# Earlier x preparation: block schedule, startup order, and a split of the even-field copies between two engines

A Trainium2 kernel in raw Bass, reviewed for correctness before it was run.

## The reference

~~~python
import numpy as np
import jax
import jax.numpy as jnp
def _softmax(x, axis=-1):
    return jax.nn.softmax(x, axis=axis)
def _gelu(x):
    return jax.nn.gelu(x, approximate=True)
def _silu(x):
    return jax.nn.silu(x)
def _sigmoid(x):
    return jax.nn.sigmoid(x)
def _layernorm(x, axis=-1, eps=1e-05):
    m = jnp.mean(x, axis=axis, keepdims=True)
    v = jnp.var(x, axis=axis, keepdims=True)
    return (x - m) / jnp.sqrt(v + eps)
def _scatter_add(tgt, idx, src, axis=0):
    return tgt.at[idx].add(src)
def _segment_sum(src, seg, n):
    return jax.ops.segment_sum(src, seg, n)
kernel_name = 'mk_dlrm_tower_d1_rec_r8_578936'
def setup_inputs(seed: int=0):
    np.random.seed(seed)
    _w = jnp.asarray
    def _rec_inputs():
        import jax
        import jax.numpy as jnp
        _tk = jax.random.key(seed)
        dense_ctx = jax.random.normal(jax.random.fold_in(_tk, 190), (1024, 16), jnp.float32)
        ids = jnp.stack([jax.random.randint(jax.random.fold_in(_tk, 200 + f), (1024,), 0, v, jnp.int32) for f, v in enumerate([1250, 125000, 12500, 12500, 1250, 1000, 1000, 125000, 1000, 125000, 12500, 1250, 1250, 1250, 1000, 12500, 1000, 1250, 1250, 1250, 1000, 1250, 1000, 1000, 12500, 1000, 1250, 12500, 1000, 1250, 1000, 1000])], axis=1)
        tbl_0 = 0.05 * jax.random.normal(jax.random.fold_in(_tk, 500 + 0), (1250, 64), jnp.float32)
        tbl_1 = 0.05 * jax.random.normal(jax.random.fold_in(_tk, 500 + 1), (125000, 64), jnp.float32)
        tbl_2 = 0.05 * jax.random.normal(jax.random.fold_in(_tk, 500 + 2), (12500, 64), jnp.float32)
        tbl_3 = 0.05 * jax.random.normal(jax.random.fold_in(_tk, 500 + 3), (12500, 64), jnp.float32)
        tbl_4 = 0.05 * jax.random.normal(jax.random.fold_in(_tk, 500 + 4), (1250, 64), jnp.float32)
        tbl_5 = 0.05 * jax.random.normal(jax.random.fold_in(_tk, 500 + 5), (1000, 64), jnp.float32)
        tbl_6 = 0.05 * jax.random.normal(jax.random.fold_in(_tk, 500 + 6), (1000, 64), jnp.float32)
        tbl_7 = 0.05 * jax.random.normal(jax.random.fold_in(_tk, 500 + 7), (125000, 64), jnp.float32)
        tbl_8 = 0.05 * jax.random.normal(jax.random.fold_in(_tk, 500 + 8), (1000, 64), jnp.float32)
        tbl_9 = 0.05 * jax.random.normal(jax.random.fold_in(_tk, 500 + 9), (125000, 64), jnp.float32)
        tbl_10 = 0.05 * jax.random.normal(jax.random.fold_in(_tk, 500 + 10), (12500, 64), jnp.float32)
        tbl_11 = 0.05 * jax.random.normal(jax.random.fold_in(_tk, 500 + 11), (1250, 64), jnp.float32)
        tbl_12 = 0.05 * jax.random.normal(jax.random.fold_in(_tk, 500 + 12), (1250, 64), jnp.float32)
        tbl_13 = 0.05 * jax.random.normal(jax.random.fold_in(_tk, 500 + 13), (1250, 64), jnp.float32)
        tbl_14 = 0.05 * jax.random.normal(jax.random.fold_in(_tk, 500 + 14), (1000, 64), jnp.float32)
        tbl_15 = 0.05 * jax.random.normal(jax.random.fold_in(_tk, 500 + 15), (12500, 64), jnp.float32)
        tbl_16 = 0.05 * jax.random.normal(jax.random.fold_in(_tk, 500 + 16), (1000, 64), jnp.float32)
        tbl_17 = 0.05 * jax.random.normal(jax.random.fold_in(_tk, 500 + 17), (1250, 64), jnp.float32)
        tbl_18 = 0.05 * jax.random.normal(jax.random.fold_in(_tk, 500 + 18), (1250, 64), jnp.float32)
        tbl_19 = 0.05 * jax.random.normal(jax.random.fold_in(_tk, 500 + 19), (1250, 64), jnp.float32)
        tbl_20 = 0.05 * jax.random.normal(jax.random.fold_in(_tk, 500 + 20), (1000, 64), jnp.float32)
        tbl_21 = 0.05 * jax.random.normal(jax.random.fold_in(_tk, 500 + 21), (1250, 64), jnp.float32)
        tbl_22 = 0.05 * jax.random.normal(jax.random.fold_in(_tk, 500 + 22), (1000, 64), jnp.float32)
        tbl_23 = 0.05 * jax.random.normal(jax.random.fold_in(_tk, 500 + 23), (1000, 64), jnp.float32)
        tbl_24 = 0.05 * jax.random.normal(jax.random.fold_in(_tk, 500 + 24), (12500, 64), jnp.float32)
        tbl_25 = 0.05 * jax.random.normal(jax.random.fold_in(_tk, 500 + 25), (1000, 64), jnp.float32)
        tbl_26 = 0.05 * jax.random.normal(jax.random.fold_in(_tk, 500 + 26), (1250, 64), jnp.float32)
        tbl_27 = 0.05 * jax.random.normal(jax.random.fold_in(_tk, 500 + 27), (12500, 64), jnp.float32)
        tbl_28 = 0.05 * jax.random.normal(jax.random.fold_in(_tk, 500 + 28), (1000, 64), jnp.float32)
        tbl_29 = 0.05 * jax.random.normal(jax.random.fold_in(_tk, 500 + 29), (1250, 64), jnp.float32)
        tbl_30 = 0.05 * jax.random.normal(jax.random.fold_in(_tk, 500 + 30), (1000, 64), jnp.float32)
        tbl_31 = 0.05 * jax.random.normal(jax.random.fold_in(_tk, 500 + 31), (1000, 64), jnp.float32)
        _rk = jax.random.fold_in(_tk, 7)
        W_top1 = 0.0606339 * jax.random.normal(jax.random.fold_in(_tk, 801), (272, 512), jnp.float32)
        W_top2 = 0.0441942 * jax.random.normal(jax.random.fold_in(_tk, 802), (512, 256), jnp.float32)
        W_top3 = 0.0625 * jax.random.normal(jax.random.fold_in(_tk, 803), (256, 1), jnp.float32)
        b_top1 = jnp.zeros((512,), jnp.float32)
        b_top2 = jnp.zeros((256,), jnp.float32)
        return (dense_ctx, ids, tbl_0, tbl_1, tbl_2, tbl_3, tbl_4, tbl_5, tbl_6, tbl_7, tbl_8, tbl_9, tbl_10, tbl_11, tbl_12, tbl_13, tbl_14, tbl_15, tbl_16, tbl_17, tbl_18, tbl_19, tbl_20, tbl_21, tbl_22, tbl_23, tbl_24, tbl_25, tbl_26, tbl_27, tbl_28, tbl_29, tbl_30, tbl_31, W_top1, b_top1, W_top2, b_top2, W_top3)
    dense_ctx, ids, tbl_0, tbl_1, tbl_2, tbl_3, tbl_4, tbl_5, tbl_6, tbl_7, tbl_8, tbl_9, tbl_10, tbl_11, tbl_12, tbl_13, tbl_14, tbl_15, tbl_16, tbl_17, tbl_18, tbl_19, tbl_20, tbl_21, tbl_22, tbl_23, tbl_24, tbl_25, tbl_26, tbl_27, tbl_28, tbl_29, tbl_30, tbl_31, W_top1, b_top1, W_top2, b_top2, W_top3 = _rec_inputs()
    def _L0_rec_setup():
        import jax, jax.numpy as jnp
        import numpy as np
        EMB_DIM = 64
        NUM_FIELDS = 32
        NUM_PAIRS = NUM_FIELDS * (NUM_FIELDS - 1) // 2
        D1 = 256
        BATCH = 256
        key = jax.random.key(seed)
        k1, k2, k3 = jax.random.split(key, 3)
        feat_emb = jax.random.normal(k1, (BATCH, NUM_FIELDS, EMB_DIM), dtype=jnp.float32)
        lim_k = float(np.sqrt(6.0 / (EMB_DIM + EMB_DIM)))
        kernel = jax.random.uniform(k2, (EMB_DIM, NUM_PAIRS, EMB_DIM), minval=-lim_k, maxval=lim_k, dtype=jnp.float32)
        lim_w = float(np.sqrt(6.0 / (NUM_PAIRS + D1)))
        W = jax.random.uniform(k3, (D1, NUM_PAIRS), minval=-lim_w, maxval=lim_w, dtype=jnp.float32)
        b = jnp.zeros((D1,), dtype=jnp.float32)
        return {'feat_emb': feat_emb, 'kernel': kernel, 'W': W, 'b': b}
    _L0_rec_all = _L0_rec_setup()
    _L0_rec_in = {k: v for k, v in _L0_rec_all.items() if k in ('kernel', 'W', 'b')}
    del _L0_rec_all
    return {'dense_ctx': dense_ctx, 'ids': ids, 'tbl_0': tbl_0, 'tbl_1': tbl_1, 'tbl_2': tbl_2, 'tbl_3': tbl_3, 'tbl_4': tbl_4, 'tbl_5': tbl_5, 'tbl_6': tbl_6, 'tbl_7': tbl_7, 'tbl_8': tbl_8, 'tbl_9': tbl_9, 'tbl_10': tbl_10, 'tbl_11': tbl_11, 'tbl_12': tbl_12, 'tbl_13': tbl_13, 'tbl_14': tbl_14, 'tbl_15': tbl_15, 'tbl_16': tbl_16, 'tbl_17': tbl_17, 'tbl_18': tbl_18, 'tbl_19': tbl_19, 'tbl_20': tbl_20, 'tbl_21': tbl_21, 'tbl_22': tbl_22, 'tbl_23': tbl_23, 'tbl_24': tbl_24, 'tbl_25': tbl_25, 'tbl_26': tbl_26, 'tbl_27': tbl_27, 'tbl_28': tbl_28, 'tbl_29': tbl_29, 'tbl_30': tbl_30, 'tbl_31': tbl_31, 'W_top1': W_top1, 'b_top1': b_top1, 'W_top2': W_top2, 'b_top2': b_top2, 'W_top3': W_top3, 'L0_rec_kernel': _L0_rec_in['kernel'], 'L0_rec_W': _L0_rec_in['W'], 'L0_rec_b': _L0_rec_in['b']}
def reference(dense_ctx, ids, tbl_0, tbl_1, tbl_2, tbl_3, tbl_4, tbl_5, tbl_6, tbl_7, tbl_8, tbl_9, tbl_10, tbl_11, tbl_12, tbl_13, tbl_14, tbl_15, tbl_16, tbl_17, tbl_18, tbl_19, tbl_20, tbl_21, tbl_22, tbl_23, tbl_24, tbl_25, tbl_26, tbl_27, tbl_28, tbl_29, tbl_30, tbl_31, W_top1, b_top1, W_top2, b_top2, W_top3, L0_rec_kernel, L0_rec_W, L0_rec_b):
    import jax
    import jax.numpy as jnp
    def _L0_rec_ref(feat_emb, kernel, W, b):
        import jax, jax.numpy as jnp
        import numpy as np
        EMB_DIM = 64
        NUM_FIELDS = 32
        NUM_PAIRS = NUM_FIELDS * (NUM_FIELDS - 1) // 2
        D1 = 256
        BATCH = 256
        num_fields = feat_emb.shape[1]
        rows, cols = np.triu_indices(num_fields, k=1)
        p = feat_emb[:, rows, :]
        q = feat_emb[:, cols, :]
        pij = jnp.einsum('bpe,dpe,bpd->bp', p, kernel, q)
        return pij @ W.T + b
    e = jnp.stack([tbl_0[ids[:, 0]], tbl_1[ids[:, 1]], tbl_2[ids[:, 2]], tbl_3[ids[:, 3]], tbl_4[ids[:, 4]], tbl_5[ids[:, 5]], tbl_6[ids[:, 6]], tbl_7[ids[:, 7]], tbl_8[ids[:, 8]], tbl_9[ids[:, 9]], tbl_10[ids[:, 10]], tbl_11[ids[:, 11]], tbl_12[ids[:, 12]], tbl_13[ids[:, 13]], tbl_14[ids[:, 14]], tbl_15[ids[:, 15]], tbl_16[ids[:, 16]], tbl_17[ids[:, 17]], tbl_18[ids[:, 18]], tbl_19[ids[:, 19]], tbl_20[ids[:, 20]], tbl_21[ids[:, 21]], tbl_22[ids[:, 22]], tbl_23[ids[:, 23]], tbl_24[ids[:, 24]], tbl_25[ids[:, 25]], tbl_26[ids[:, 26]], tbl_27[ids[:, 27]], tbl_28[ids[:, 28]], tbl_29[ids[:, 29]], tbl_30[ids[:, 30]], tbl_31[ids[:, 31]]], axis=1)
    z = _L0_rec_ref(e, L0_rec_kernel, L0_rec_W, L0_rec_b)
    z = z.reshape(z.shape[0], -1)
    h = jnp.concatenate([z, dense_ctx], axis=1)
    h = jnp.maximum(h @ W_top1 + b_top1, 0.0)
    h = jnp.maximum(h @ W_top2 + b_top2, 0.0)
    y = h @ W_top3
    return y
_drawn_inputs = setup_inputs
def setup_inputs(seed=0):
    import zlib
    import numpy as np
    out = dict(_drawn_inputs(seed))
    spreads = {'b_top1': (0.0, 0.1), 'b_top2': (0.0, 0.1), 'L0_rec_b': (0.0, 0.1)}
    factors = {'tbl_0': 3.415,
     'tbl_1': 3.217,
     'tbl_2': 3.405,
     'tbl_3': 3.231,
     'tbl_4': 3.594,
     'tbl_5': 3.265,
     'tbl_6': 3.116,
     'tbl_7': 3.077,
     'tbl_8': 3.344,
     'tbl_9': 2.946,
     'tbl_10': 3.409,
     'tbl_11': 3.097,
     'tbl_12': 3.148,
     'tbl_13': 3.492,
     'tbl_14': 3.197,
     'tbl_15': 3.256,
     'tbl_16': 3.382,
     'tbl_17': 3.08,
     'tbl_18': 3.412,
     'tbl_19': 2.936,
     'tbl_20': 3.023,
     'tbl_21': 3.476,
     'tbl_22': 3.531,
     'tbl_23': 3.113,
     'tbl_24': 3.219,
     'tbl_25': 3.124,
     'tbl_26': 3.24,
     'tbl_27': 3.385,
     'tbl_28': 3.569,
     'tbl_29': 3.36,
     'tbl_30': 3.25,
     'tbl_31': 3.29}
    for name, (base, spread) in spreads.items():
        noise = np.random.default_rng([zlib.crc32(name.encode()), seed]).standard_normal(out[name].shape)
        drawn = base * np.exp(spread * noise) if base else spread * noise
        out[name] = jnp.asarray(drawn.astype(out[name].dtype))
    for name, factor in factors.items():
        out[name] = (out[name] * factor).astype(out[name].dtype)
    return out
~~~

## The kernel before

This version passed the check below.

~~~python
import numpy as np
import concourse.bass as bass
from concourse import mybir
from contextlib import ExitStack
F32 = mybir.dt.float32
F32R = mybir.dt.float32r
I32 = mybir.dt.int32
ALU = mybir.AluOpType
ACT = mybir.ActivationFunctionType
FIELDS, DIM, BATCH, DENSE = 32, 64, 1024, 16
P = 128
ROWS = 512
PASSES = BATCH // ROWS
BT = ROWS // P
BLOCKS = FIELDS // 2
NBLOCKS = PASSES * BLOCKS
UNITS = BLOCKS * BLOCKS
STEPS = UNITS // 2
NSTEPS = PASSES * STEPS
QUADS = STEPS // 2
NQUADS = PASSES * QUADS
CHUNK = 16
CHUNKS = UNITS // CHUNK
QUAD_UNITS = 4
KSLOTS = 8
BUFS = 3
AHEAD = 2
K_AHEAD = 3
XSLOTS = 6
Q_UNITS = 64
QUARTERS = UNITS // Q_UNITS
C_OUT, H1, H2 = 256, 512, 256
PAIR_ROWS = QUARTERS * P
def pass_units():
    units = []
    for n in range(BLOCKS):
        if n % 2:
            units += [(2 * n - 1, n - 1), (2 * n + 1, n)]
        for m in range(n):
            units += [(2 * n + 1, m), (2 * n, m)]
    return units
PASS_UNITS = pass_units()
def unit_pairs(unit):
    j, m = unit
    return [(i, j) if i < j else None for i in (2 * m, 2 * m + 1)]
def pij_row(w, half):
    q, v = w // Q_UNITS, w % Q_UNITS
    return P * q + 32 * (v % 4) + 2 * (v // 4) + half
def quad_block(k):
    units = PASS_UNITS[QUAD_UNITS * (k % QUADS):QUAD_UNITS * (k % QUADS + 1)]
    return k // QUADS * BLOCKS + max(j // 2 for j, _ in units)
def block_places():
    first, last = {}, {}
    for k in range(NQUADS):
        for j, _ in PASS_UNITS[QUAD_UNITS * (k % QUADS):QUAD_UNITS * (k % QUADS + 1)]:
            b = k // QUADS * BLOCKS + j // 2
            first.setdefault(b, k)
            last[b] = k
    places = {1: 0}
    for b in range(AHEAD, NBLOCKS):
        places[b] = places[b - 1] + 3
        if b < BLOCKS:
            places[b] = min(places[b], first[b - 1] + 1)
        if b >= XSLOTS:
            places[b] = max(places[b], last[b - XSLOTS] + 1)
        assert places[b] <= first[b]
    return {b: places[b] for b in range(AHEAD, NBLOCKS)}
BLOCK_PLACES = block_places()
assert len(set(BLOCK_PLACES.values())) == len(BLOCK_PLACES)
BLOCK_AT = {k: b for b, k in BLOCK_PLACES.items()}
STARTUP = [("k", 0), ("k", 1), ("x", 0), ("x", 1), ("k", 2)]
CHUNK_AT = {CHUNK // QUAD_UNITS * (c - K_AHEAD): c for c in range(K_AHEAD, CHUNKS)}
def build(nc, dense_t, ids, tables, w_pair, b_pair, w1, b1, w2, b2, w3, kraw, ident_in, sel_in, out):
    k_scratch = nc.dram_tensor("k_split", (CHUNKS, 2, 2, DIM, 1024), F32, kind="Internal").ap()
    ctx = ExitStack()
    with ctx:
        def sb(name, shape, dt=F32):
            return ctx.enter_context(nc.sbuf_tensor(name, shape, dt))
        def sem(name):
            return ctx.enter_context(nc.semaphore(name))
        xt = sb("xt", [P, NBLOCKS * ROWS])
        xr = sb("xr", [P, XSLOTS, 2, 2, ROWS], F32R)
        gathered = [sb(f"gathered{i}", [P, BT, P]) for i in range(2)]
        xsplit = [sb(f"xsplit{i}", [P, 2, ROWS], F32R) for i in range(2)]
        kslot = [sb(f"kslot{i}", [P, QUAD_UNITS, P], F32R) for i in range(KSLOTS)]
        ksplit = [sb(f"ksplit{i}", [P, 2, 1024]) for i in range(2)]
        prod = sb("prod", [P, 4, 2, ROWS])
        pij_sb = [sb(f"pij{p}", [P, QUARTERS, ROWS]) for p in range(PASSES)]
        w_eff = sb("w_eff", [P, QUARTERS, H1])
        b_eff = sb("b_eff", [P, H1 // P])
        b1_sb = sb("b1_sb", [P, H1 // P])
        bp_sb = sb("bp_sb", [P, C_OUT // P])
        ident = sb("ident", [P, P])
        sel = sb("sel", [P, 62])
        idx = sb("idx", [P, BATCH // P, FIELDS], I32)
        def part_of(start, rows, cols):
            return xt[0:rows, start:start + cols], start + cols
        second = BLOCKS * ROWS
        wp_sb, at = part_of(second, P, 2 * PAIR_ROWS)
        w1_sb, at = part_of(at, P, 2 * H1)
        wp_sb = wp_sb.rearrange("p (c n) -> p c n", c=2)
        w1_sb = w1_sb.rearrange("p (c n) -> p c n", c=2)
        assert at <= second + 4 * ROWS
        w1d_sb, at = part_of(0, DENSE, H1)
        w2_sb, at = part_of(at, P, 4 * H2)
        w2_sb = w2_sb.rearrange("p (c n) -> p c n", c=4)
        w3_sb, at = part_of(at, P, 2)
        b2_sb, at = part_of(at, P, 2)
        dense_sb, at = part_of(at, DENSE, BATCH)
        assert at <= second
        TOWER_LOADS = 5
        h1_sb = [xt[:, second + 4 * p * ROWS:second + 4 * (p + 1) * ROWS].rearrange("p (c n) -> p c n", c=4)
                 for p in range(PASSES)]
        h2_sb = [xt[:, second + (8 + 2 * p) * ROWS:second + (10 + 2 * p) * ROWS].rearrange("p (c n) -> p c n", c=2)
                 for p in range(PASSES)]
        y_sb = ksplit[0][0:1, 0, 0:BATCH]
        t_ps = ctx.enter_context(nc.psum_tensor("t_ps", [P, BUFS, 2, ROWS], F32))
        acc = ctx.enter_context(nc.psum_tensor("acc", [P, ROWS], F32))
        tp = ctx.enter_context(nc.psum_tensor("tp", [P, ROWS], F32))
        banks = [t_ps[:, i // 2, i % 2, :] for i in range(2 * BUFS)]
        consts_in = sem("consts_in")
        idx_in = sem("idx_in")
        w_in = sem("w_in")
        block_in = [sem(f"block_in{i}") for i in range(2)]
        transposed = sem("transposed")
        x_hi_done = sem("x_hi_done")
        x_lo_done = sem("x_lo_done")
        x_ready = sem("x_ready")
        kraw_in = [sem(f"kraw_in{i}") for i in range(2)]
        k_hi_done = sem("k_hi_done")
        k_lo_done = sem("k_lo_done")
        k_stored = [sem(f"k_stored{i}") for i in range(2)]
        kslot_in = [sem(f"kslot_in{i}") for i in range(KSLOTS)]
        t_ready = sem("t_ready")
        prod_ready = sem("prod_ready")
        summed = sem("summed")
        pij_ready = sem("pij_ready")
        w_eff_mm = sem("w_eff_mm")
        w_eff_done = sem("w_eff_done")
        tower_in = sem("tower_in")
        mm_done = sem("mm_done")
        act_done = sem("act_done")
        out_done = sem("out_done")
        block = ctx.enter_context(nc.Block())
        @block.sync
        def _(sp):
            def load_raw(c):
                sp.dma_start(ksplit[c % 2][:, 1, :], kraw[c, :, :]).then_inc(kraw_in[c % 2], 16)
            def store_split(c):
                sp.wait_ge(k_lo_done, c + 1)
                for a in range(2):
                    sp.dma_start(k_scratch[c, a, :, :, :].rearrange("s d x -> d s x"),
                                 ksplit[c % 2][64 * a:64 * a + 64, :, :]).then_inc(k_stored[c % 2], 16)
            def load_next_raw(c):
                sp.wait_ge(k_stored[c % 2], 32 * (c // 2 + 1))
                if c + 2 < CHUNKS:
                    load_raw(c + 2)
            def load_slot(k):
                c, v = k % QUADS * QUAD_UNITS // CHUNK, k * QUAD_UNITS % CHUNK
                src = k_scratch[c, v // 8, :, :, P * (v % 8):P * (v % 8 + QUAD_UNITS)]
                sp.dma_start(kslot[k % KSLOTS][:].rearrange("p u n -> p (u n)").bitcast(F32),
                             src.rearrange("s d x -> (s d) x")).then_inc(kslot_in[k % KSLOTS], 16)
            sp.dma_start(idx[:], ids.rearrange("(t p) f -> p t f", p=P)).then_inc(idx_in, 16)
            load_raw(0)
            load_raw(1)
            sp.dma_start(ident[:], ident_in).then_inc(consts_in, 16)
            sp.dma_start(sel[:], sel_in).then_inc(consts_in, 16)
            for dst, src in ((wp_sb, w_pair.rearrange("(c p) n -> p c n", p=P)),
                             (w1_sb, w1[0:C_OUT, :].rearrange("(c p) n -> p c n", p=P)),
                             (bp_sb[:], b_pair), (b1_sb[:], b1)):
                sp.dma_start(dst, src).then_inc(w_in, 16)
            for c in range(K_AHEAD):
                store_split(c)
                load_next_raw(c)
                if c < 2:
                    for k in range(CHUNK // QUAD_UNITS * c, CHUNK // QUAD_UNITS * (c + 1)):
                        load_slot(k)
            for k in range(NQUADS):
                if k in CHUNK_AT:
                    store_split(CHUNK_AT[k])
                if k - 2 in CHUNK_AT:
                    load_next_raw(CHUNK_AT[k - 2])
                if k + KSLOTS < NQUADS:
                    sp.wait_ge(t_ready, 2 * k + 2)
                    load_slot(k + KSLOTS)
                if k == QUADS + 4:
                    sp.wait_ge(prod_ready, STEPS)
                    for dst, src in ((w1d_sb, w1[C_OUT:C_OUT + DENSE, :]),
                                     (w2_sb, w2.rearrange("(c p) n -> p c n", p=P)),
                                     (w3_sb, w3), (b2_sb, b2), (dense_sb, dense_t)):
                        sp.dma_start(dst, src).then_inc(tower_in, 16)
            sp.wait_ge(act_done, PASSES * (4 + 2 + 1))
            sp.dma_start(out, y_sb).then_inc(out_done, 16)
            sp.wait_ge(out_done, 16)
        @block.gpsimd
        def _(pool):
            pool.wait_ge(idx_in, 16)
            for b in range(NBLOCKS):
                p, n = b // BLOCKS, b % BLOCKS
                if b >= 2:
                    pool.wait_ge(transposed, b - 1)
                for t in range(BT):
                    for half in range(2):
                        f = 2 * n + half
                        pool.indirect_dma_start(
                            out=gathered[b % 2][:, t, DIM * half:DIM * (half + 1)], out_offset=None,
                            in_=tables[f],
                            in_offset=bass.IndirectOffsetOnAxis(ap=idx[:, p * BT + t, f:f + 1], axis=0),
                        ).then_inc(block_in[b % 2], 16)
        @block.tensor
        def _(pe):
            def transpose_block(b):
                pe.wait_ge(block_in[b % 2], P * (b // 2 + 1))
                if b:
                    pe.wait_ge(x_hi_done, b)
                for t in range(BT):
                    mm = pe.transpose(tp[:, t * P:(t + 1) * P], gathered[b % 2][:, t, :], ident[:])
                mm.then_inc(transposed, 1)
            def fold_weights():
                pe.wait_ge(w_in, 64)
                for m in range(QUARTERS):
                    for c in range(2):
                        pe.matmul(banks[m], wp_sb[:, c, P * m:P * (m + 1)], w1_sb[:, c, :],
                                  start=(c == 0), stop=(c == 1))
                for m in range(H1 // P):
                    for c in range(2):
                        mm = pe.matmul(banks[4][:, m:m + 1], w1_sb[:, c, P * m:P * (m + 1)], bp_sb[:, c:c + 1],
                                       start=(c == 0), stop=(c == 1))
                mm.then_inc(w_eff_mm, 1)
            block_seen = [-1]
            def products(k):
                pe.wait_ge(kslot_in[k % KSLOTS], 16 * (k // KSLOTS + 1))
                for s in (2 * k, 2 * k + 1):
                    if s % 2 or s < 2 * BUFS:
                        if s >= BUFS:
                            pe.wait_ge(prod_ready, s - BUFS + 1)
                    for h in range(2):
                        w = 2 * s + h
                        j, m = PASS_UNITS[w % UNITS]
                        b = w // UNITS * BLOCKS + j // 2
                        if b > block_seen[0] or (quad_block(k) == b and j % 2 == 0):
                            pe.wait_ge(x_ready, 2 * b + (1 if j % 2 else 2))
                            block_seen[0] = max(b, block_seen[0])
                        for part in range(2):
                            mm = pe.matmul(t_ps[:, s % BUFS, h, :], kslot[k % KSLOTS][:, w % QUAD_UNITS, :],
                                           xr[:, b % XSLOTS, j % 2, part, :], start=(part == 0), stop=(part == 1))
                    mm.then_inc(t_ready, 1)
            def sum_over_e(k):
                c = k % (Q_UNITS // QUAD_UNITS)
                if k and c == 0:
                    pe.wait_ge(pij_ready, k * QUAD_UNITS // Q_UNITS)
                pe.wait_ge(prod_ready, 2 * k + 2)
                for g in range(QUAD_UNITS):
                    mm = pe.matmul(acc[32 * g:32 * g + 32, :], sel[:, 30 - 2 * c:62 - 2 * c],
                                   prod[:, 2 * (k % 2) + g // 2, g % 2, :],
                                   start=(c == 0), stop=(c == Q_UNITS // QUAD_UNITS - 1))
                mm.then_inc(summed, 1)
            pe.wait_ge(consts_in, 32)
            fold_weights()
            for b in range(AHEAD):
                transpose_block(b)
            pe.wait_ge(w_eff_done, 1)
            for k in range(NQUADS):
                if k in BLOCK_AT:
                    transpose_block(BLOCK_AT[k])
                products(k)
                if k:
                    sum_over_e(k - 1)
            sum_over_e(NQUADS - 1)
            count = [0]
            def layer_bank(rows, terms):
                n = count[0]
                count[0] += 1
                if n >= len(banks):
                    pe.wait_ge(act_done, n - len(banks) + 1)
                for k, (w, x) in enumerate(terms):
                    mm = pe.matmul(banks[n % len(banks)][0:rows, :], w, x, start=(k == 0), stop=(k == len(terms) - 1))
                mm.then_inc(mm_done, 1)
            pe.wait_ge(tower_in, 16 * TOWER_LOADS)
            for p in range(PASSES):
                pe.wait_ge(pij_ready, QUARTERS * (p + 1))
                for m in range(4):
                    layer_bank(P, [(w1d_sb[:, P * m:P * (m + 1)], dense_sb[:, p * ROWS:(p + 1) * ROWS])]
                               + [(w_eff[:, c, P * m:P * (m + 1)], pij_sb[p][:, c, :]) for c in range(QUARTERS)])
            for p in range(PASSES):
                pe.wait_ge(act_done, 4 * p + 4)
                for m in range(2):
                    layer_bank(P, [(w2_sb[:, c, P * m:P * (m + 1)], h1_sb[p][:, c, :]) for c in range(4)])
            for p in range(PASSES):
                pe.wait_ge(act_done, 8 + 2 * p + 2)
                layer_bank(1, [(w3_sb[:, c:c + 1], h2_sb[p][:, c, :]) for c in range(2)])
        @block.vector
        def _(dve):
            def split_k(c):
                dve.wait_ge(k_hi_done, c + 1)
                nc.vector.tensor_tensor(ksplit[c % 2][:, 1, :].bitcast(F32R), ksplit[c % 2][:, 1, :],
                                        ksplit[c % 2][:, 0, :], ALU.subtract).then_inc(k_lo_done, 1)
            def split_x(b):
                dve.wait_ge(x_hi_done, b + 1)
                nc.vector.tensor_tensor(xsplit[b % 2][:, 1, :], xt[:, b * ROWS:(b + 1) * ROWS],
                                        xsplit[b % 2][:, 0, :].bitcast(F32), ALU.subtract).then_inc(x_lo_done, 1)
            def multiply(s):
                first, m0 = s // STEPS * BLOCKS, PASS_UNITS[2 * s % UNITS][1]
                m1 = PASS_UNITS[2 * s % UNITS + 1][1]
                start = (first + m0) * ROWS
                if m0 == m1:
                    x = xt[:, start:start + ROWS].unsqueeze(1).to_broadcast([P, 2, ROWS])
                else:
                    x = xt[:, start:start + 2 * ROWS].rearrange("p (h n) -> p h n", h=2)
                dve.wait_ge(t_ready, s + 1)
                if s % 2 == 0 and s >= 4:
                    dve.wait_ge(summed, s // 2 - 1)
                nc.vector.tensor_tensor(prod[:, s % 4, :, :], t_ps[:, s % BUFS, :, :], x, ALU.mult)\
                  .then_inc(prod_ready, 1)
            for kind, n in STARTUP:
                split_x(n) if kind == "x" else split_k(n)
            for k in range(NQUADS):
                needed = k in BLOCK_AT and quad_block(k) == BLOCK_AT[k]
                if needed:
                    split_x(BLOCK_AT[k])
                multiply(2 * k)
                if k in BLOCK_AT and not needed:
                    split_x(BLOCK_AT[k])
                multiply(2 * k + 1)
                if k in CHUNK_AT:
                    split_k(CHUNK_AT[k])
        @block.scalar
        def _(act):
            def copy(dst, src):
                return nc.scalar.activation(dst, src, ACT.Copy)
            def round_k(c):
                act.wait_ge(kraw_in[c % 2], 16 * (c // 2 + 1))
                copy(ksplit[c % 2][:, 0, :].bitcast(F32R), ksplit[c % 2][:, 1, :]).then_inc(k_hi_done, 1)
            def prepare_x(b):
                act.wait_ge(transposed, b + 1)
                if b == BLOCKS:
                    act.wait_ge(w_eff_mm, 1)
                copy(xsplit[b % 2][:, 0, :], tp[:])
                copy(xt[:, b * ROWS:(b + 1) * ROWS], tp[:]).then_inc(x_hi_done, 1)
                act.wait_ge(x_lo_done, b + 1)
                for f in (1, 0):
                    for half in range(2):
                        last = copy(xr[64 * half:64 * half + 64, b % XSLOTS, f, :, :],
                                    xsplit[b % 2][64 * f:64 * f + 64, :, :].bitcast(F32))
                    last.then_inc(x_ready, 1)
            for kind, n in STARTUP:
                prepare_x(n) if kind == "x" else round_k(n)
                if (kind, n) == ("k", 1):
                    act.wait_ge(w_eff_mm, 1)
                    for m in range(QUARTERS):
                        copy(w_eff[:, m, :], banks[m])
                    for m in range(H1 // P):
                        last = nc.scalar.activation(b_eff[:, m:m + 1], banks[4][:, m:m + 1], ACT.Identity,
                                                    bias=b1_sb[:, m:m + 1])
                    last.then_inc(w_eff_done, 1)
            for k in range(NQUADS):
                if k in BLOCK_AT:
                    prepare_x(BLOCK_AT[k])
                if k in CHUNK_AT:
                    round_k(CHUNK_AT[k])
                if QUAD_UNITS * (k + 1) % Q_UNITS == 0:
                    q = QUAD_UNITS * k // Q_UNITS
                    act.wait_ge(summed, k + 1)
                    copy(pij_sb[q // QUARTERS][:, q % QUARTERS, :], acc[:]).then_inc(pij_ready, 1)
            count = [0]
            def finish(dst, rows, bias):
                n = count[0]
                count[0] += 1
                act.wait_ge(mm_done, n + 1)
                src = banks[n % len(banks)][0:rows, :]
                if bias is None:
                    copy(dst, src).then_inc(act_done, 1)
                else:
                    nc.scalar.activation(dst, src, ACT.Relu, bias=bias).then_inc(act_done, 1)
            act.wait_ge(w_eff_done, 1)
            act.wait_ge(tower_in, 16 * TOWER_LOADS)
            for p in range(PASSES):
                for m in range(4):
                    finish(h1_sb[p][:, m, :], P, b_eff[:, m:m + 1])
            for p in range(PASSES):
                for m in range(2):
                    finish(h2_sb[p][:, m, :], P, b2_sb[:, m:m + 1])
            for p in range(PASSES):
                finish(y_sb[:, p * ROWS:(p + 1) * ROWS], 1, None)
def lay_out(inputs):
    a = {k: np.asarray(v) for k, v in inputs.items()}
    rows, cols = np.triu_indices(FIELDS, k=1)
    number = {(int(i), int(j)): p for p, (i, j) in enumerate(zip(rows, cols))}
    k_in, w_in = a["L0_rec_kernel"], a["L0_rec_W"]
    kraw = np.zeros((CHUNKS, 2, DIM, CHUNK // 2, 2, DIM), k_in.dtype)
    w_pair = np.zeros((C_OUT, PAIR_ROWS), w_in.dtype)
    for w, unit in enumerate(PASS_UNITS):
        c, v = w // CHUNK, w % CHUNK
        for half, pair in enumerate(unit_pairs(unit)):
            if pair is not None:
                kraw[c, v // 8, :, v % 8, half, :] = k_in[:, number[pair], :]
                w_pair[:, pij_row(w, half)] = w_in[:, number[pair]]
    sel = np.zeros((P, 62), np.float32)
    sel[0:64, 30] = 1.0
    sel[64:128, 31] = 1.0
    def columns(x):
        return np.ascontiguousarray(x.reshape(-1, P).T)
    return {
        "dense_t": np.ascontiguousarray(a["dense_ctx"].T), "ids": a["ids"],
        **{f"tbl_{f}": a[f"tbl_{f}"] for f in range(FIELDS)},
        "w_pair": w_pair, "b_pair": columns(a["L0_rec_b"]),
        "w1": a["W_top1"], "b1": columns(a["b_top1"]), "w2": a["W_top2"], "b2": columns(a["b_top2"]),
        "w3": columns(a["W_top3"]), "kraw": kraw.reshape(CHUNKS, P, 1024),
        "ident": np.eye(P, dtype=np.float32), "sel": sel,
    }
def kernel(**inputs):
    import concourse.bacc as bacc
    from concourse.bass_utils import run_bass_kernel_spmd
    arrays = {f"{k}_dram": np.ascontiguousarray(v) for k, v in lay_out(inputs).items()}
    nc = bacc.Bacc("TRN2", target_bir_lowering=False, num_devices=1)
    d = {k[:-5]: nc.dram_tensor(k, v.shape, mybir.dt.from_np(v.dtype), kind="ExternalInput").ap()
         for k, v in arrays.items()}
    out = nc.dram_tensor("y_dram", (1, BATCH), F32, kind="ExternalOutput").ap()
    build(nc, d["dense_t"], d["ids"], [d[f"tbl_{f}"] for f in range(FIELDS)], d["w_pair"], d["b_pair"], d["w1"],
          d["b1"], d["w2"], d["b2"], d["w3"], d["kraw"], d["ident"], d["sel"], out)
    r = run_bass_kernel_spmd(nc, [arrays], core_ids=[0])
    return np.asarray(r.results[0]["y_dram"]).reshape(BATCH, 1)
~~~

## The change

The change shortens the stretch at the start of the pair-product pipeline, where TensorE waits for freshly gathered and split x blocks. For the first eight blocks, VectorE copies the even-field half into `xr` while ScalarE copies the odd half. The single `x_ready` counter becomes `x_odd_ready`, `x_even_early` and `x_even_ready`. Block placement is recomputed, chunk rounding moves ahead of block preparation on ScalarE, and the weight fold is interleaved with the first two transposes.

~~~diff
--- before.py
+++ after.py
@@ -26,8 +26,9 @@
 BUFS = 3
 AHEAD = 2
 K_AHEAD = 3
 XSLOTS = 6
+EARLY = 8
 Q_UNITS = 64
 QUARTERS = UNITS // Q_UNITS
 C_OUT, H1, H2 = 256, 512, 256
 PAIR_ROWS = QUARTERS * P
@@ -59,17 +60,19 @@
     places = {1: 0}
     for b in range(AHEAD, NBLOCKS):
         places[b] = places[b - 1] + 3
         if b < BLOCKS:
-            places[b] = min(places[b], first[b - 1] + 1)
+            places[b] = min(places[b], max(b - 1, first[b] - 1))
+        if places[b] % (Q_UNITS // QUAD_UNITS) == Q_UNITS // QUAD_UNITS - 1:
+            places[b] -= 1
         if b >= XSLOTS:
             places[b] = max(places[b], last[b - XSLOTS] + 1)
         assert places[b] <= first[b]
     return {b: places[b] for b in range(AHEAD, NBLOCKS)}
 BLOCK_PLACES = block_places()
 assert len(set(BLOCK_PLACES.values())) == len(BLOCK_PLACES)
 BLOCK_AT = {k: b for b, k in BLOCK_PLACES.items()}
-STARTUP = [("k", 0), ("k", 1), ("x", 0), ("x", 1), ("k", 2)]
+STARTUP = [("k", 0), ("k", 1), ("x", 0), ("k", 2), ("x", 1)]
 CHUNK_AT = {CHUNK // QUAD_UNITS * (c - K_AHEAD): c for c in range(K_AHEAD, CHUNKS)}
 def build(nc, dense_t, ids, tables, w_pair, b_pair, w1, b1, w2, b2, w3, kraw, ident_in, sel_in, out):
     k_scratch = nc.dram_tensor("k_split", (CHUNKS, 2, 2, DIM, 1024), F32, kind="Internal").ap()
     ctx = ExitStack()
@@ -124,9 +127,11 @@
         block_in = [sem(f"block_in{i}") for i in range(2)]
         transposed = sem("transposed")
         x_hi_done = sem("x_hi_done")
         x_lo_done = sem("x_lo_done")
-        x_ready = sem("x_ready")
+        x_odd_ready = sem("x_odd_ready")
+        x_even_early = sem("x_even_early")
+        x_even_ready = sem("x_even_ready")
         kraw_in = [sem(f"kraw_in{i}") for i in range(2)]
         k_hi_done = sem("k_hi_done")
         k_lo_done = sem("k_lo_done")
         k_stored = [sem(f"k_stored{i}") for i in range(2)]
@@ -215,20 +220,20 @@
                     pe.wait_ge(x_hi_done, b)
                 for t in range(BT):
                     mm = pe.transpose(tp[:, t * P:(t + 1) * P], gathered[b % 2][:, t, :], ident[:])
                 mm.then_inc(transposed, 1)
-            def fold_weights():
-                pe.wait_ge(w_in, 64)
-                for m in range(QUARTERS):
+            def fold_weights(quarters):
+                for m in quarters:
                     for c in range(2):
                         pe.matmul(banks[m], wp_sb[:, c, P * m:P * (m + 1)], w1_sb[:, c, :],
                                   start=(c == 0), stop=(c == 1))
+            def fold_bias():
                 for m in range(H1 // P):
                     for c in range(2):
                         mm = pe.matmul(banks[4][:, m:m + 1], w1_sb[:, c, P * m:P * (m + 1)], bp_sb[:, c:c + 1],
                                        start=(c == 0), stop=(c == 1))
                 mm.then_inc(w_eff_mm, 1)
-            block_seen = [-1]
+            seen = {}
             def products(k):
                 pe.wait_ge(kslot_in[k % KSLOTS], 16 * (k // KSLOTS + 1))
                 for s in (2 * k, 2 * k + 1):
                     if s % 2 or s < 2 * BUFS:
@@ -237,11 +242,16 @@
                     for h in range(2):
                         w = 2 * s + h
                         j, m = PASS_UNITS[w % UNITS]
                         b = w // UNITS * BLOCKS + j // 2
-                        if b > block_seen[0] or (quad_block(k) == b and j % 2 == 0):
-                            pe.wait_ge(x_ready, 2 * b + (1 if j % 2 else 2))
-                            block_seen[0] = max(b, block_seen[0])
+                        if b > seen.get(j % 2, -1):
+                            seen[j % 2] = b
+                            if j % 2:
+                                pe.wait_ge(x_odd_ready, b + 1)
+                            elif b < EARLY:
+                                pe.wait_ge(x_even_early, b + 1)
+                            else:
+                                pe.wait_ge(x_even_ready, b - EARLY + 1)
                         for part in range(2):
                             mm = pe.matmul(t_ps[:, s % BUFS, h, :], kslot[k % KSLOTS][:, w % QUAD_UNITS, :],
                                            xr[:, b % XSLOTS, j % 2, part, :], start=(part == 0), stop=(part == 1))
                     mm.then_inc(t_ready, 1)
@@ -255,11 +265,14 @@
                                    prod[:, 2 * (k % 2) + g // 2, g % 2, :],
                                    start=(c == 0), stop=(c == Q_UNITS // QUAD_UNITS - 1))
                 mm.then_inc(summed, 1)
             pe.wait_ge(consts_in, 32)
-            fold_weights()
-            for b in range(AHEAD):
-                transpose_block(b)
+            pe.wait_ge(w_in, 64)
+            fold_weights(range(0, 3))
+            transpose_block(0)
+            fold_weights(range(3, QUARTERS))
+            fold_bias()
+            transpose_block(1)
             pe.wait_ge(w_eff_done, 1)
             for k in range(NQUADS):
                 if k in BLOCK_AT:
                     transpose_block(BLOCK_AT[k])
@@ -298,8 +311,14 @@
             def split_x(b):
                 dve.wait_ge(x_hi_done, b + 1)
                 nc.vector.tensor_tensor(xsplit[b % 2][:, 1, :], xt[:, b * ROWS:(b + 1) * ROWS],
                                         xsplit[b % 2][:, 0, :].bitcast(F32), ALU.subtract).then_inc(x_lo_done, 1)
+                if b < EARLY:
+                    dve.wait_ge(x_lo_done, b + 1)
+                    for half in range(2):
+                        last = nc.vector.tensor_copy(xr[64 * half:64 * half + 64, b % XSLOTS, 0, :, :],
+                                                     xsplit[b % 2][0:64, :, :].bitcast(F32))
+                    last.then_inc(x_even_early, 1)
             def multiply(s):
                 first, m0 = s // STEPS * BLOCKS, PASS_UNITS[2 * s % UNITS][1]
                 m1 = PASS_UNITS[2 * s % UNITS + 1][1]
                 start = (first + m0) * ROWS
@@ -314,14 +333,14 @@
                   .then_inc(prod_ready, 1)
             for kind, n in STARTUP:
                 split_x(n) if kind == "x" else split_k(n)
             for k in range(NQUADS):
-                needed = k in BLOCK_AT and quad_block(k) == BLOCK_AT[k]
-                if needed:
-                    split_x(BLOCK_AT[k])
+                b = BLOCK_AT.get(k)
+                if b is not None and b < EARLY:
+                    split_x(b)
                 multiply(2 * k)
-                if k in BLOCK_AT and not needed:
-                    split_x(BLOCK_AT[k])
+                if b is not None and b >= EARLY:
+                    split_x(b)
                 multiply(2 * k + 1)
                 if k in CHUNK_AT:
                     split_k(CHUNK_AT[k])
         @block.scalar
@@ -334,31 +353,33 @@
             def prepare_x(b):
                 act.wait_ge(transposed, b + 1)
                 if b == BLOCKS:
                     act.wait_ge(w_eff_mm, 1)
+                if b - 2 in range(EARLY):
+                    act.wait_ge(x_even_early, b - 1)
                 copy(xsplit[b % 2][:, 0, :], tp[:])
                 copy(xt[:, b * ROWS:(b + 1) * ROWS], tp[:]).then_inc(x_hi_done, 1)
                 act.wait_ge(x_lo_done, b + 1)
-                for f in (1, 0):
+                for f in (1, 0) if b >= EARLY else (1,):
                     for half in range(2):
                         last = copy(xr[64 * half:64 * half + 64, b % XSLOTS, f, :, :],
                                     xsplit[b % 2][64 * f:64 * f + 64, :, :].bitcast(F32))
-                    last.then_inc(x_ready, 1)
+                    last.then_inc(x_odd_ready if f else x_even_ready, 1)
             for kind, n in STARTUP:
                 prepare_x(n) if kind == "x" else round_k(n)
-                if (kind, n) == ("k", 1):
+                if (kind, n) == ("x", 0):
                     act.wait_ge(w_eff_mm, 1)
                     for m in range(QUARTERS):
                         copy(w_eff[:, m, :], banks[m])
                     for m in range(H1 // P):
                         last = nc.scalar.activation(b_eff[:, m:m + 1], banks[4][:, m:m + 1], ACT.Identity,
                                                     bias=b1_sb[:, m:m + 1])
                     last.then_inc(w_eff_done, 1)
             for k in range(NQUADS):
+                if k in CHUNK_AT:
+                    round_k(CHUNK_AT[k])
                 if k in BLOCK_AT:
                     prepare_x(BLOCK_AT[k])
-                if k in CHUNK_AT:
-                    round_k(CHUNK_AT[k])
                 if QUAD_UNITS * (k + 1) % Q_UNITS == 0:
                     q = QUAD_UNITS * k // Q_UNITS
                     act.wait_ge(summed, k + 1)
                     copy(pij_sb[q // QUARTERS][:, q % QUARTERS, :], acc[:]).then_inc(pij_ready, 1)
~~~

## The check

The check is the build for the chip, then a run in the instruction-level simulator with its race detector on. The run must end, and the outputs must be finite and agree with the reference within bounds. The ways it can end:

A. it passes
B. a data race: two accesses to the same memory (SBUF, PSUM or DRAM) that nothing orders, a PSUM bank conflict among them
C. a semaphore race: a wait that different increments can meet, or an increment or clear that is not ordered with a wait and can change what the wait sees
D. deadlock or hang: instructions wait on each other for ever, whether the build finds the cycle, the simulator stops, or the run times out
E. NaN or inf turns up in an output or on the way
F. wrong values: finite, but they differ from the reference by more than the check allows
G. a read of memory that was never written or still holds another tile's data, or an access out of bounds
H. the build refuses the kernel: no space, an operand or instruction that the hardware rules do not allow, or a check of the builder such as low-precision accumulation
I. the chip stops the program with an error

## The review, before the run

**`xsplit`, the buffer with a new reader.** VectorE now reads `xsplit[b % 2][0:64, :, :]` after ScalarE may have moved on.
- The next writer of part 0 is ScalarE in `prepare_x(b + 2)`. It is held by `act.wait_ge(x_even_early, b - 1)` under `if b - 2 in range(EARLY)`. For b = 2..9 that demands 1..8, exactly the count after `split_x(b - 2)`.
- Part 1 is rewritten by VectorE only after `x_hi_done`, which ScalarE raises behind that same wait.
- The copy's read of part 1 follows VectorE's own write through `dve.wait_ge(x_lo_done, b + 1)`, so the same-engine dependency is covered.

**`xr` slots.** Each slot serves b and b+6.
- VectorE writes face 0 for b < 8. ScalarE writes face 1 always, and face 0 from b = 8. The two faces are disjoint bytes.
- Reuse is ordered by TensorE's last read, then `transposed`, ScalarE, `x_hi_done` and VectorE. This needs place[b] > last[b-6].
- Recomputed places for b = 2..31 are 1, 2, 3, 5, 8, 11, 14, 17, 20, 23, 26, 29, 32, 35, 38, 41, 44, 49, 57, 64, 67, 70, 73, 76, 78, 81, 84, 87, 90, 93.
- The tight cases are 49 against last[13] = 48, 57 against last[14] = 56, and 64 against last[15] = 63. Each transpose precedes `products(k)` and follows `products(k-1)`.
- All places are distinct and at or below `first`, so both assertions hold.
- ScalarE's first face-0 write over a VectorE one (b = 8 over b = 2) follows its `x_even_early` waits.

**Semaphore counts.** Each new counter has one incrementing engine.
- `x_odd_ready` rises once per block, and the wait is b+1.
- `x_even_early` rises for b = 0..7, and the wait is b+1.
- `x_even_ready` rises from b = 8, and the wait is `b - EARLY + 1`.
- Blocks never decrease within either parity, so `seen` skips no needed wait. Even blocks 0 and 16 are never used.
- The increment on the second of two copies covers the first, because VectorE is in order. ScalarE already relied on the same pattern.

**Deadlock, startup.** TensorE does folds 0–2, transpose 0, fold 3, bias, transpose 1. ScalarE does k0, k1, x0, weight copies, k2, x1; VectorE does k0, k1, x0, k2, x1.
- Transpose 1 needs `x_hi_done` 1, raised before the weight copies.
- `w_eff_mm` does not depend on transpose 1.
- `round_k(2)` needs raw chunk 2, which SP loads after storing chunk 0. No cycle.

**Deadlock, steady state.**
- Places equal `first` only for b = 2 (k = 1) and b = 3 (k = 2). Both are below EARLY, so `split_x(b)` runs before `multiply(2 * k)`, and TensorE transposes before `products(k)`. While VectorE waits there, `prod_ready` is already 2k, which lets TensorE reach the transpose.
- From b = 8 the split follows `multiply(2 * k)`, and every place is strictly below `first` (14 against 16, 17 against 20).
- ScalarE's `summed` waits at k = 15, 31, 47, … need TensorE's next quad. Its blocks are already prepared, even at k = 32 and 64 where a transpose comes first.
- `round_k(c)` ahead of `prepare_x` waits for a raw load issued on SP six quads earlier, or before the first quad for c = 3 and 4.

**`xt` in `multiply`.** The highest block read in group n is at most n. `split_x(n)` has waited for its `x_hi_done` by then; k = 2 reads blocks 2 and 3.

**PSUM.** Folds use banks 0–4 of `t_ps`. Products wait for `w_eff_done`, and `tp` is guarded by `x_hi_done`. The interleaved transpose is in another bank and splits no accumulation group.

**Operands and numerics.** The copy moves 64 partitions from 0 to 0 or 64 with one SBUF input. The Trainium skill's VectorE page ties its hang to two SBUF inputs in different quadrants, so that does not apply. Values in `xsplit` are already rounded to F32R, so the second rounding changes nothing. No name from the old scheme is left in use.

**Least trusted place:** the VectorE `tensor_copy` into `xr` and its hand-over of `xsplit`, a new producer on a path ScalarE alone had served. Its waits close with exact numbers.

A 89%, B 4%, C 1%, D 3%, E 0.5%, F 1%, G 0.5%, H 1%, I 0%.

Forecast: A.

## The result

The version passed the check.

## An earlier try

An earlier version of this change failed with a data race:

~~~text
PsumBankConflict: PSUM bank conflict (core 0): DVE READ(tp) and the earlier Activation READ(tp) both use PSUM bank 7, partitions 0-31, and nothing orders them: the earlier instruction is Activation instruction #4 and engine DVE is only synchronized with Activation instructions through #3. Two engines may not access one 2048-byte PSUM bank within the same 32-partition quadrant at the same time, reads included and whether or not their bytes overlap (here partitions 0-127 on Activation and 0-127 on DVE): the bank is one single-ported RAM per partition and the hardware does not arbitrate. On trn2 the NEFF runs to completion and NRT reports TRAINIUM_NC_ERROR_TYPE_PSUM_COLLISION (NRT_EXEC_COMPLETED_WITH_ERR, code 1004), a colliding read can return corrupted data and a colliding Activation or DVE write is mostly dropped; measured for every pairing of a PE write, an Activation read or write and a DVE read or write in one block, clean across quadrants and across banks. Order the two with a semaphore wait, or put them on different banks. (neuron-cc's scheduler fences such pairs, in a pass concourse does not run; Tile serializes the accesses to each PSUM bank.)
[cut]
~~~

From that version to this one:

~~~diff
--- before.py
+++ after.py
@@ -127,7 +127,6 @@
         block_in = [sem(f"block_in{i}") for i in range(2)]
         transposed = sem("transposed")
         x_hi_done = sem("x_hi_done")
-        xt_done = sem("xt_done")
         x_lo_done = sem("x_lo_done")
         x_odd_ready = sem("x_odd_ready")
         x_even_early = sem("x_even_early")
@@ -218,8 +217,7 @@
             def transpose_block(b):
                 pe.wait_ge(block_in[b % 2], P * (b // 2 + 1))
                 if b:
-                    pe.wait_ge(xt_done, b)
-                    pe.wait_ge(x_lo_done, b)
+                    pe.wait_ge(x_hi_done, b)
                 for t in range(BT):
                     mm = pe.transpose(tp[:, t * P:(t + 1) * P], gathered[b % 2][:, t, :], ident[:])
                 mm.then_inc(transposed, 1)
@@ -312,8 +310,8 @@
                                         ksplit[c % 2][:, 0, :], ALU.subtract).then_inc(k_lo_done, 1)
             def split_x(b):
                 dve.wait_ge(x_hi_done, b + 1)
-                nc.vector.tensor_tensor(xsplit[b % 2][:, 1, :], tp[:], xsplit[b % 2][:, 0, :].bitcast(F32),
-                                        ALU.subtract).then_inc(x_lo_done, 1)
+                nc.vector.tensor_tensor(xsplit[b % 2][:, 1, :], xt[:, b * ROWS:(b + 1) * ROWS],
+                                        xsplit[b % 2][:, 0, :].bitcast(F32), ALU.subtract).then_inc(x_lo_done, 1)
                 if b < EARLY:
                     dve.wait_ge(x_lo_done, b + 1)
                     for half in range(2):
@@ -358,8 +356,8 @@
                     act.wait_ge(w_eff_mm, 1)
                 if b - 2 in range(EARLY):
                     act.wait_ge(x_even_early, b - 1)
-                copy(xsplit[b % 2][:, 0, :], tp[:]).then_inc(x_hi_done, 1)
-                copy(xt[:, b * ROWS:(b + 1) * ROWS], tp[:]).then_inc(xt_done, 1)
+                copy(xsplit[b % 2][:, 0, :], tp[:])
+                copy(xt[:, b * ROWS:(b + 1) * ROWS], tp[:]).then_inc(x_hi_done, 1)
                 act.wait_ge(x_lo_done, b + 1)
                 for f in (1, 0) if b >= EARLY else (1,):
                     for half in range(2):
~~~

## Why

The earlier try decides one place, `tp`, the PSUM bank into which TensorE transposes each x block. The rest rests on reading the code and on one clean run with the race detector on.

**`tp`.** In the earlier try `split_x` subtracted straight from `tp[:]`. It started on `x_hi_done`, which ScalarE raised after its first copy out of `tp`. ScalarE's second copy, into `xt`, also read `tp` and raised only `xt_done`, so both engines could read the bank at once.

The tool refused the pair: "engine DVE is only synchronized with Activation instructions through #3". Counting ScalarE's activations from 1 gives `round_k(0)`, `round_k(1)`, the copy to `xsplit`, then the copy to `xt`. On that count #3 carries the increment and #4 is the unordered read.

In this version, as in the kernel before, VectorE reads `xt[:, b * ROWS:(b + 1) * ROWS]` instead, and the increment sits on the later copy: `copy(xt[:, b * ROWS:(b + 1) * ROWS], tp[:]).then_inc(x_hi_done, 1)`. That one increment publishes both copies to VectorE. It also frees the bank for the next transpose through `pe.wait_ge(x_hi_done, b)`.

**`xsplit`.** VectorE's early copies read a buffer that ScalarE refills two blocks later. `act.wait_ge(x_even_early, b - 1)` asks for 1 to 8 at b = 2 to 9, the count after those copies. A second path exists. `prepare_x(b + 1)` waits for the next block's `x_lo_done`, and VectorE raises that behind the same copies in its own order. Whether the new wait is needed on top was not run.

**VectorE reading its own result.** `dve.wait_ge(x_lo_done, b + 1)` stands between the subtraction and the copies. The Trainium skill's page "VectorE: DVE Perf Modes" says that program order alone does not make such a read safe. Without the wait, part 1 of `xr` could take old bytes (not run).

**`xr` slots.** A slot serves blocks b and b + 6. The places satisfy `last[b - XSLOTS] + 1`; the tight ones are 49, 57 and 64 for blocks 19, 20 and 21. The old block's last matmul therefore precedes the new block's transpose on TensorE. `transposed`, then `x_hi_done`, carry that order to ScalarE and VectorE.

**Counts.** `x_even_ready` starts at block 8, so TensorE waits for `b - EARLY + 1`, which is 1 at that block. Had it been `b + 1`, TensorE would stop at k = 16 waiting for 9. The ninth increment belongs to block 16, whose transpose TensorE issues later, at k = 38. TensorE would wait for a count that ScalarE cannot raise before that transpose (not run).

**Order of the early splits.** Block 3 has place 2 and is first used in quad 2. VectorE runs `split_x(3)` before `multiply(4)`, because 3 is below `EARLY`. In the other order, `multiply(4)` would come first in VectorE's code and wait for `t_ready`. TensorE's matmul for it waits for `x_odd_ready` at 4. That count needs the `x_lo_done` of the split still behind the multiply, so the engines would stop (not run).

**Startup.** `x_hi_done` reaches 1 inside `prepare_x(0)`, ahead of ScalarE's wait for `w_eff_mm`, and TensorE issues `fold_bias` ahead of `transpose_block(1)`. No cycle forms. The folds use banks 0 to 4, and the interleaved transpose writes `tp`, which the tool places in bank 7.

The evidence does not settle whether the change is faster. Only the `tp` wiring, unchanged here from the kernel before, was run in a failing form, so the need for each new wait is reading alone.

## On a chip

The Trainium skill's page "PSUM — Partial Sum Buffer" says that two engines reading one bank and quadrant at once is an error on the chip too, so the ordering on `tp` matters there as well. The page "SBUF — State Buffer" says a VectorE copy in a 2-port mode blocks GpSimd from writing DMA descriptors, so the new early copies may delay the gathers; no timing is shown. Nothing shown tells how the chip's float32r results compare with the simulator's.

## The review in hindsight

The forecast was right. What decided it was working with numbers: the full list of places checked against `first` and `last`, the waits on `x_even_early` of 1 to 8, and `b - EARLY + 1` matched to a counter that begins at block 8. The startup and steady-state traces ruled out the hang that a reordering across engines could have made.

Its thinnest step is "`tp` is guarded by `x_hi_done`", one clause for the bank on which the earlier try failed. It does not say why that holds: ScalarE reads `tp` twice, the increment is on the second read, and VectorE reads `xt` rather than `tp`. All three can be read from `prepare_x` and `split_x`. The conclusion was correct, and the wiring is that of the kernel before, which passed, but the clause does not separate this wiring from one that raises the count between the two reads.

On `xsplit` the review credits the `x_even_early` wait and does not mention the next block's `x_lo_done`, which also orders the reuse. That does not change the verdict.

## What to carry to other kernels

When one engine reads a PSUM bank several times and another engine joins on a semaphore, check which read carries the increment; an increment on an earlier read does not order the later ones, and unordered reads by two engines of one bank in one quadrant already conflict. If the second engine reads an SBUF copy instead, check that the increment it waits for follows that copy. Either way, check that the bank's next writer waits for every engine that reads the bank. When one counter is split into several, recount the base of every wait from the first trip that raises each new counter.
